# A change to a kernel

A Trainium2 kernel in Tile. Each change is traced through the code before it is run; then its result is given, and at the end why.

## The inputs

From the reference program:

~~~python
kernel_name = 'mk_xattn_seq_d1_seqx_r4_95ed9b'
~~~

The reference program's inputs, by name, type and shape:

~~~text
x: float32 [4, 512, 512]
ctx_2048: float32 [4, 512, 512]
mask_BxS2_bf1: bool [4, 512]
L0_xattn_ln1_w: float32 [512]
L0_xattn_ln1_b: float32 [512]
L0_xattn_q_w: float32 [512, 512]
L0_xattn_q_b: float32 [512]
L0_xattn_k_w: float32 [512, 512]
L0_xattn_k_b: float32 [512]
L0_xattn_v_w: float32 [512, 512]
L0_xattn_v_b: float32 [512]
L0_xattn_cproj_w: float32 [512, 512]
L0_xattn_cproj_b: float32 [512]
L0_xattn_ln2_w: float32 [512]
L0_xattn_ln2_b: float32 [512]
L0_xattn_fc_w: float32 [512, 2048]
L0_xattn_fc_b: float32 [2048]
L0_xattn_proj_w: float32 [2048, 512]
L0_xattn_proj_b: float32 [512]
~~~

## The kernel

This version passes the check below.

~~~python
from contextlib import ExitStack
import numpy as np
import concourse.bass as bass
import concourse.tile as tile
from concourse import mybir
from concourse.bass import ts
from concourse.masks import make_identity
from concourse._compat import with_exitstack
F32 = mybir.dt.float32
U8 = mybir.dt.uint8
AF = mybir.ActivationFunctionType
ALU = mybir.AluOpType
PSUM = bass.MemoryType.PSUM
FMAX = float(np.finfo(np.float32).max)
EPS = 1e-5
P = 128
B, L, D, H = 4, 512, 512, 16
HD = D // H
INNER = 4 * D
NT = L // P
ND = D // P
NG = ND
HG = H // NG
NF = INNER // P
NQ = 4
FQ = NF // NQ
NI = P // HD
NW = B * NG
AHEAD = 3
LAG = 4
ON_PE = (0, 3, 6)
WARM = 14
PW = 2 * NT * HG * HD
LN1W, LN1B, QB, KB, LN2W, LN2B, FCB = 0, 4, 8, 12, 16, 20, 24
NVEC = 24 + NF
@with_exitstack
def xattn_block(ctx: ExitStack, tc: tile.TileContext, x, encT, mask, q_w, k_w, v_w, c_w, fc_w, p_w, vecs, rows, out):
    nc = tc.nc
    scale = float(np.float32(1.0) / np.sqrt(HD).astype(np.float32))
    const = ctx.enter_context(tc.tile_pool(name="const", bufs=1))
    one = ctx.enter_context(tc.tile_pool(name="one", bufs=1))
    two = ctx.enter_context(tc.tile_pool(name="two", bufs=2))
    kqp = ctx.enter_context(tc.tile_pool(name="kqp", bufs=4))
    five = ctx.enter_context(tc.tile_pool(name="five", bufs=5))
    six = ctx.enter_context(tc.tile_pool(name="six", bufs=6))
    tiles = ctx.enter_context(tc.tile_pool(name="tiles", bufs=4))
    small = ctx.enter_context(tc.tile_pool(name="small", bufs=4))
    ps_sc = ctx.enter_context(tc.tile_pool(name="ps_sc", bufs=1, space=PSUM))
    ps_acc = ctx.enter_context(tc.tile_pool(name="ps_acc", bufs=4, space=PSUM))
    ctx.enter_context(tc.manual_schedule())
    ident = const.tile([P, P], F32, tag="ident", name="ident")
    vec = const.tile([P, NVEC], F32, tag="vec", name="vec")
    row = const.tile([P, 3, D], F32, tag="row", name="row")
    m8 = const.tile([P, B, L], U8, tag="m8", name="m8")
    nhalf = const.tile([P, NT], F32, tag="nhalf", name="nhalf")
    wc = const.tile([P, ND, D], F32, tag="wc", name="wc")
    S = {}
    def acc_tile(name):
        return ps_acc.tile([P, D], F32, tag="acc", name=name)
    def ln_stat(key, t, src):
        if t == 0:
            S["mv", key] = small.tile([P, NT, 2], F32, tag="mv", name=f"mv{key[0]}_{key[1]}")
        st = small.tile([P, 6], F32, tag="st", name=f"st{key[0]}_{key[1]}_{t}")
        nc.vector.bn_stats(st, src)
        nc.vector.bn_aggr(S["mv", key][:, t, :], st)
    def ln_rs(key):
        ve = small.tile([P, NT], F32, tag="ve", name=f"ve{key[0]}_{key[1]}")
        nc.gpsimd.tensor_scalar(ve, S["mv", key][:, :, 1], EPS, 1.0, ALU.add, ALU.mult)
        rs = small.tile([P, NT], F32, tag="rs", name=f"rs{key[0]}_{key[1]}")
        nc.gpsimd.tensor_tensor(rs, ve, nhalf, ALU.pow)
        S["rs", key] = rs
    def ln_norm(key, t, dst, src):
        nc.vector.tensor_scalar(
            dst, src, S["mv", key][:, t, 0:1], S["rs", key][:, t : t + 1], ALU.subtract, ALU.mult
        )
    def ln_turn(key, d, xn, dst):
        w, bi = (LN1W, LN1B) if key[0] == 1 else (LN2W, LN2B)
        tp = acc_tile(f"tp{key[0]}_{key[1]}_{d}")
        for t in range(NT):
            nc.tensor.transpose(tp[:, ts(t, P)], xn[t][:, ts(d, P)], ident)
        wd, bd = vec[:, w + d : w + d + 1], vec[:, bi + d : bi + d + 1]
        if d % 2:
            nc.vector.tensor_scalar(dst[:, d, :], tp, wd, bd, ALU.mult, ALU.add)
        else:
            nc.scalar.activation(dst[:, d, :], tp, AF.Identity, bias=bd, scale=wd)
    def queue(b):
        return nc.gpsimd if b else nc.sync
    def load_enc(b):
        S["eT", b] = one.tile([P, ND, L], F32, tag="encT", name=f"encT_{b}")
        for d in range(ND):
            queue(b).dma_start(out=S["eT", b][:, d, :], in_=encT[b, ts(d, P), :])
    def load_x(b):
        S["xn", b] = [tiles.tile([P, D], F32, tag="xn", name=f"xn1_{b}_{t}") for t in range(NT)]
        for t in range(NT):
            queue(b).dma_start(out=S["xn", b][t], in_=x[b, ts(t, P), :])
    def ln1(b):
        xn = S["xn", b]
        for t in range(NT):
            ln_stat((1, b), t, xn[t])
        ln_rs((1, b))
        for t in range(NT):
            ln_norm((1, b), t, xn[t], xn[t])
    def ln1_turn(b, d):
        if d == 0:
            S["xT", b] = one.tile([P, ND, L], F32, tag="xT", name=f"xT_{b}")
        ln_turn((1, b), d, S["xn", b], S["xT", b])
    def make_mb(b):
        mb = one.tile([P, L], F32, tag="mb", name=f"mb_{b}")
        nc.vector.tensor_scalar(mb, m8[:, b, :], 0.0, FMAX, ALU.is_equal, ALU.mult)
        S["mb", b] = mb
    def load_w(w, queue=nc.gpsimd, names=("wk", "wq", "wv")):
        g = w % NG
        for n, src in (("wk", k_w), ("wq", q_w), ("wv", v_w)):
            if n in names:
                S[n, w] = two.tile([P, ND, P], F32, tag=n, name=f"{n}_{w}")
                queue.dma_start(out=S[n, w], in_=src[:, g, :, :])
    def prep_k(w):
        b, g = divmod(w, NG)
        kT = kqp.tile([P, L], F32, tag="kT", name=f"kT_{w}")
        acc = acc_tile(f"acck_{w}")
        for d in range(ND):
            nc.tensor.matmul(acc, S["wk", w][:, d, :], S["eT", b][:, d, :], start=(d == 0), stop=(d == ND - 1))
        nc.scalar.activation(kT, acc, AF.Identity, bias=vec[:, KB + g : KB + g + 1], scale=1.0)
        S["kT", w] = kT
    def prep_q(w):
        b, g = divmod(w, NG)
        qT = kqp.tile([P, L], F32, tag="qT", name=f"qT_{w}")
        acc = acc_tile(f"accq_{w}")
        for d in range(ND):
            nc.tensor.matmul(acc, S["wq", w][:, d, :], S["xT", b][:, d, :], start=(d == 0), stop=(d == ND - 1))
        nc.vector.tensor_scalar(qT, acc, vec[:, QB + g : QB + g + 1], -scale, ALU.add, ALU.mult)
        S["qT", w] = qT
    def prep_v(w):
        b, g = divmod(w, NG)
        v = five.tile([P, NT, P], F32, tag="v", name=f"v_{w}")
        acc = acc_tile(f"accv_{w}")
        for t in range(NT):
            for d in range(ND):
                nc.tensor.matmul(
                    acc[:, ts(t, P)], S["eT", b][:, d, ts(t, P)], S["wv", w][:, d, :],
                    start=(d == 0), stop=(d == ND - 1),
                )
        bias = row[:, 0, ts(g, P)]
        nc.vector.tensor_tensor(
            v, acc.rearrange("p (t f) -> p t f", t=NT), bias[:, None, :].broadcast_to([P, NT, P]), ALU.add
        )
        S["v", w] = v
    def scores(w, qt):
        if qt == 0:
            S["sums", w] = small.tile([P, NT, HG], F32, tag="sums", name=f"sums_{w}")
        qT, kT, sums = S["qT", w], S["kT", w], S["sums", w]
        sc = ps_sc.tile([P, HG, L], F32, tag="sc", name=f"sc_{w}_{qt}")
        for h in range(HG):
            r = slice(h * HD, (h + 1) * HD)
            nc.tensor.matmul(sc[:, h, :], qT[r, ts(qt, P)], kT[r, :], start=True, stop=True)
        ps = []
        for h in range(HG):
            s = six.tile([P, L], F32, tag="s", name=f"s_{w}_{qt}_{h}")
            mn = small.tile([P, 1], F32, tag="mn", name=f"mn_{w}_{qt}_{h}")
            nc.vector.tensor_tensor_reduce(
                out=s, in0=sc[:, h, :], in1=S["mb", w // NG], scale=1.0, scalar=FMAX,
                op0=ALU.add, op1=ALU.min, accum_out=mn,
            )
            nc.scalar.activation(s, s, AF.Exp, bias=mn, scale=-1.0, accum_out=sums[:, qt, h : h + 1])
            ps.append(s)
        S["ps", w, qt] = ps
    def turn(w, qt):
        half, q = divmod(qt, 2)
        if 2 * w + half in ON_PE:
            if q == 0:
                S["pT", w, half] = two.tile([P, 2, NT, HG, P], F32, tag="tb", name=f"pT_{w}_{half}")
            for h in range(HG):
                tp = acc_tile(f"tpp_{w}_{qt}_{h}")
                for t in range(NT):
                    nc.tensor.transpose(tp[:, ts(t, P)], S["ps", w, qt][h][:, ts(t, P)], ident)
                o = S["pT", w, half][:, q, :, h, :]
                if h % 2:
                    nc.vector.tensor_copy(o, tp.rearrange("p (t q) -> p t q", t=NT))
                else:
                    nc.scalar.copy(o, tp.rearrange("p (t q) -> p t q", t=NT))
            return
        if q == 0:
            S["tb", w, half] = two.tile([P, NI, PW + 2 * HD], F32, tag="tb", name=f"tb_{w}_{half}")
        tb = S["tb", w, half]
        tv = tb[:, :, :PW].rearrange("p j (a t h q) -> p a h t j q", a=2, t=NT, h=HG)
        for h in range(HG):
            nc.vector.transpose(tv[:, q, h], S["ps", w, qt][h])
        rs = two.tile([P, HG], F32, tag="rsq", name=f"rsq_{w}_{qt}")
        nc.vector.reciprocal(rs, S["sums", w][:, qt, :])
        rr = two.tile([P, HG, HD], F32, tag="rrq", name=f"rrq_{w}_{qt}")
        nc.vector.tensor_copy(rr, rs[:, :, None].broadcast_to([P, HG, HD]))
        nc.vector.transpose(tb[:, :, PW + q * HD : PW + (q + 1) * HD], rr.rearrange("p h d -> p (h d)"))
        if q == 0:
            return
        pT = one.tile([P, NI, PW + 2 * HD], F32, tag="pT", name=f"pT_{w}_{half}")
        for d in range(NI):
            for i in (0, 2, 1, 3):
                j = (i + d) % NI
                nc.sync.dma_start(out=pT[ts(j, HD), i], in_=tb[ts(i, HD), j])
        S["pT", w, half] = pT
    def over_sums(w, half):
        if 2 * w + half not in ON_PE:
            return
        rs = small.tile([P, 2 * HG], F32, tag="rsum", name=f"rsum_{w}_{half}")
        nc.vector.reciprocal(rs, S["sums", w][:, 2 * half : 2 * half + 2, :].rearrange("p t h -> p (t h)"))
        rr = one.tile([P, 2 * HG, HD], F32, tag="rr", name=f"rr_{w}_{half}")
        nc.vector.tensor_copy(rr, rs[:, :, None].broadcast_to([P, 2 * HG, HD]))
        S["rr", w, half] = rr.rearrange("p a d -> p (a d)")
    def turn_sums(w, half):
        if 2 * w + half not in ON_PE:
            return
        tp = acc_tile(f"tpr_{w}_{half}")
        for q in range(2):
            nc.tensor.transpose(tp[:, ts(q, P)], S["rr", w, half][:, ts(q, P)], ident)
        rb = one.tile([P, 2 * P], F32, tag="rb", name=f"rb_{w}_{half}")
        nc.scalar.copy(rb, tp[:, : 2 * P])
        S["rb", w, half] = rb
    def attend(w, half):
        b, g = divmod(w, NG)
        if g == 0 and half == 0:
            S["oT", b] = one.tile([P, NG, L], F32, tag="oT", name=f"oT_{b}")
        v, pT = S["v", w], S["pT", w, half]
        on_pe = 2 * w + half in ON_PE
        av = acc_tile(f"av_{w}_{half}")
        o = S["oT", b][:, g, ts(half, 2 * P)]
        if on_pe:
            shape, kw = "p (a q) -> p a q", dict(a=2)
            p = [[pT[:, :, t, h, :] for h in range(HG)] for t in range(NT)]
            r = S["rb", w, half].rearrange(shape, **kw)
        else:
            shape, kw = "p (a i q) -> p a i q", dict(a=2, i=NI)
            pv = pT[:, :, :PW].rearrange("p i (a t h q) -> p t h a i q", a=2, t=NT, h=HG)
            p = [[pv[:, t, h] for h in range(HG)] for t in range(NT)]
            r = pT[:, :, PW:].rearrange("p i (a q) -> p a i q", a=2)
        for t in range(NT):
            for h in range(HG):
                nc.tensor.matmul(
                    av[ts(h, HD), : 2 * P].rearrange(shape, **kw), v[:, t, ts(h, HD)], p[t][h],
                    start=(t == 0), stop=(t == NT - 1),
                )
        nc.vector.tensor_tensor(o.rearrange(shape, **kw), av[:, : 2 * P].rearrange(shape, **kw), r, ALU.mult)
    def load_hid(b, ts_):
        for t in ts_:
            S["hid", b, t] = six.tile([P, D], F32, tag="hid", name=f"hid_{b}_{t}")
            nc.gpsimd.dma_start(out=S["hid", b, t], in_=x[b, ts(t, P), :])
        for t in ts_:
            nc.gpsimd.tensor_tensor(S["hid", b, t], S["hid", b, t], row[:, 1, :], ALU.add)
    def cproj(b, t):
        acc = acc_tile(f"accc_{b}_{t}")
        for g in range(NG):
            nc.tensor.matmul(acc, S["oT", b][:, g, ts(t, P)], wc[:, g, :], start=(g == 0), stop=(g == NG - 1))
        h = S["hid", b, t]
        nc.vector.tensor_tensor(h, acc, h, ALU.add)
        ln_stat((2, b), t, h)
    def ln2(b):
        for f in range(FQ - 1):
            load_fc(b, f)
        ln_rs((2, b))
        S["yn", b] = [tiles.tile([P, D], F32, tag="xn", name=f"xn2_{b}_{t}") for t in range(NT)]
        for t in range(NT):
            h = S["hid", b, t]
            ln_norm((2, b), t, S["yn", b][t], h)
            nc.gpsimd.tensor_tensor(h, h, row[:, 2, :], ALU.add)
    def ln2_turn(b, d):
        if d == 0:
            S["yT", b] = one.tile([P, ND, L], F32, tag="yT", name=f"yT_{b}")
        ln_turn((2, b), d, S["yn", b], S["yT", b])
    def load_fc(b, f):
        S["fw", b, f] = tiles.tile([P, ND, P], F32, tag="fw", name=f"fw_{b}_{f}")
        nc.gpsimd.dma_start(out=S["fw", b, f], in_=fc_w[:, f, :, :])
    def load_p(b, f):
        S["pw", b, f] = tiles.tile([P, D], F32, tag="pw", name=f"pw_{b}_{f}")
        nc.gpsimd.dma_start(out=S["pw", b, f], in_=p_w[ts(f, P), :])
    def fc(b, f):
        q, k = divmod(f, FQ)
        if f + FQ - 1 < NF:
            load_fc(b, f + FQ - 1)
        if k == 0:
            S["gT", b, q] = two.tile([P, FQ, L], F32, tag="gT", name=f"gT_{b}_{q}")
        acc = acc_tile(f"accf_{b}_{f}")
        for d in range(ND):
            nc.tensor.matmul(acc, S["fw", b, f][:, d, :], S["yT", b][:, d, :], start=(d == 0), stop=(d == ND - 1))
        nc.scalar.activation(
            S["gT", b, q][:, k, :], acc, AF.Gelu_apprx_tanh, bias=vec[:, FCB + f : FCB + f + 1], scale=1.0
        )
        if q == 0:
            load_p(b, f)
    def proj(b, q, t):
        acc = acc_tile(f"accp_{b}_{q}_{t}")
        for k in range(FQ):
            nc.tensor.matmul(
                acc, S["gT", b, q][:, k, ts(t, P)], S["pw", b, q * FQ + k], start=(k == 0), stop=(k == FQ - 1)
            )
        h = S["hid", b, t]
        nc.vector.tensor_tensor(h, acc, h, ALU.add)
        if q == NQ - 1:
            nc.sync.dma_start(out=out[b, ts(t, P), :], in_=h)
        elif t == NT - 1:
            for k in range(FQ):
                load_p(b, (q + 1) * FQ + k)
    CHAIN, TURN = 3.4, 0.5
    def do(fn):
        return [(0.0, fn)]
    def A(w):
        if w >= NW:
            return []
        return do(lambda: load_w(w + 1) if w + 1 < NW else None) + [
            (CHAIN, lambda: prep_k(w)),
            (CHAIN, lambda: prep_q(w)),
            (CHAIN, lambda: prep_v(w)),
        ]
    def C(b):
        return [(CHAIN, lambda t=t: cproj(b, t)) for t in range(NT)]
    def turns1(b):
        return [(TURN, lambda d=d: ln1_turn(b, d)) for d in range(ND)]
    def turns2(b):
        return [(TURN, lambda d=d: ln2_turn(b, d)) for d in range(ND)]
    def FC(b, q):
        return [(CHAIN, lambda f=f: fc(b, f)) for f in range(q * FQ, (q + 1) * FQ)]
    def PJ(b, q):
        return [(CHAIN, lambda t=t: proj(b, q, t)) for t in range(NT)]
    def inputs(b):
        return do(lambda: load_x(b)), do(lambda: ln1(b)), turns1(b), do(lambda: load_enc(b))
    def run(work, budget=None):
        spent = 0.0
        while work and (budget is None or spent + work[0][0] / 2 <= budget):
            cost, fn = work.pop(0)
            fn()
            spent += cost
        return spent
    load_w(0, nc.sync, ("wk",))
    nc.scalar.dma_start(out=vec, in_=vecs)
    make_identity(nc, ident)
    nc.gpsimd.memset(nhalf, -0.5)
    load_enc(0)
    load_w(0, nc.sync, ("wv",))
    load_x(0)
    load_w(0, nc.sync, ("wq",))
    warm = acc_tile("warm")
    for _ in range(WARM):
        nc.tensor.matmul(warm[:, :P], ident, ident, start=True, stop=True)
    nc.sync.dma_start(out=row, in_=rows[None, :, :].broadcast_to([P, 3, D]))
    nc.sync.dma_start(out=m8, in_=mask[None, :, :].broadcast_to([P, B, L]))
    load_w(1)
    ln1(0)
    prep_k(0)
    prep_v(0)
    prep_k(1)
    prep_v(1)
    run(turns1(0))
    make_mb(0)
    prep_q(0)
    first = [[] for _ in range(NW)]
    later = [[] for _ in range(NW)]
    x1, x2, x3, x4 = inputs(1)
    first[0] = do(lambda: load_w(2)) + [(CHAIN, lambda: prep_q(1))] + x1 + A(2) + A(3)[:2]
    first[1] = x2 + [(CHAIN, lambda: prep_q(3))] + x3 + A(3)[-1:] + x4
    later[1] = A(4)
    first[2] = A(5)
    first[3] = A(6)
    for b in range(1, B):
        w = b * NG
        p = b - 1
        x1, x2, x3, x4 = inputs(b + 1) if b + 1 < B else ([], [], [], [])
        lo, hi = (do(lambda p=p, r=r: load_hid(p, r)) for r in ((0, 1), (2, 3)))
        a3 = A(w + AHEAD)
        p3 = PJ(b - 2, 3) if b > 1 else []
        first[w - 1] += x1
        if b + 1 < B:
            first[w] = x2 + lo + a3[:-1] + p3 + x3 + hi + a3[-1:] + x4
            p3 = []
        else:
            first[w] = lo + a3[:-1] + p3[:2] + hi + a3[-1:]
            p3 = p3[2:]
        later[w] = C(p)
        a3 = A(w + 1 + AHEAD) or p3
        first[w + 1] = do(lambda p=p: ln2(p)) + a3[:-1] + turns2(p) + a3[-1:] + FC(p, 0) + FC(p, 1)
        first[w + 2] = A(w + 2 + AHEAD) + PJ(p, 0) + FC(p, 2)
        f3 = FC(p, 3)
        first[w + 3] = A(w + 3 + AHEAD) + PJ(p, 1) + f3[:2]
        if b + 1 < B:
            first[w + 3] += PJ(p, 2) + f3[2:]
    nc.gpsimd.dma_start(out=wc, in_=c_w)
    for w in range(NW):
        if w and w % NG == 0:
            make_mb(w // NG)
        work, rest = first[w], later[w]
        share = sum(c for c, _ in work + rest) / NT
        due = 0.0
        for qt in range(NT):
            u = w * NT + qt
            ready = u >= LAG and u % 2 == 0
            at = divmod((u - LAG) // 2, 2)
            if ready:
                turn_sums(*at)
            scores(w, qt)
            if ready:
                attend(*at)
            if qt == 2:
                work, rest = work + rest, []
            due += share / 2
            due -= run(work, due)
            turn(w, qt)
            if u % 2 == 1:
                over_sums(w, qt // 2)
            due += share / 2
            due -= run(work, due)
        run(work + rest)
    b = B - 1
    p2, p3 = PJ(b - 1, 2), PJ(b - 1, 3)
    run(p2[:2])
    turn_sums(NW - 1, 0)
    attend(NW - 1, 0)
    run(p2[2:] + f3[2:])
    turn_sums(NW - 1, 1)
    attend(NW - 1, 1)
    load_hid(b, (0, 1))
    run(p3[:2])
    load_hid(b, (2, 3))
    run(C(b))
    ln2(b)
    run(p3[2:])
    run(turns2(b))
    f3 = FC(b, 3)
    run(FC(b, 0) + FC(b, 1) + PJ(b, 0) + FC(b, 2) + PJ(b, 1) + f3[:2] + PJ(b, 2) + f3[2:] + PJ(b, 3))
def kernel(**inputs):
    import concourse.bacc as bacc
    from concourse.bass_utils import run_bass_kernel_spmd
    a = {k.replace("L0_xattn_", ""): np.ascontiguousarray(v) for k, v in inputs.items()}
    def chunks(v):
        return v.reshape(-1, P).T
    def by_partition(w):
        return np.ascontiguousarray(w.reshape(-1, P, w.shape[1]).transpose(1, 0, 2))
    def by_chunk(w):
        return np.ascontiguousarray(w.reshape(-1, P, w.shape[1] // P, P).transpose(1, 2, 0, 3))
    arrays = {
        "x": a["x"],
        "encT": np.ascontiguousarray(a["ctx_2048"].transpose(0, 2, 1)),
        "mask": a["mask_BxS2_bf1"].view(np.uint8),
        "q_w": by_chunk(a["q_w"]),
        "k_w": by_chunk(a["k_w"]),
        "v_w": by_chunk(a["v_w"]),
        "c_w": by_partition(a["cproj_w"]),
        "fc_w": by_chunk(a["fc_w"]),
        "p_w": a["proj_w"],
        "vecs": np.ascontiguousarray(
            np.concatenate([chunks(a[n]) for n in ("ln1_w", "ln1_b", "q_b", "k_b", "ln2_w", "ln2_b", "fc_b")], axis=1)
        ),
        "rows": np.stack([a["v_b"], a["cproj_b"], a["proj_b"]]),
    }
    arrays = {f"{n}_dram": v for n, v in arrays.items()}
    nc = bacc.Bacc("TRN2", target_bir_lowering=False, num_devices=1)
    args = [
        nc.dram_tensor(n, v.shape, mybir.dt.from_np(v.dtype), kind="ExternalInput").ap() for n, v in arrays.items()
    ]
    args.append(nc.dram_tensor("out_dram", (B, L, D), F32, kind="ExternalOutput").ap())
    with tile.TileContext(nc) as tc:
        xattn_block(tc, *args)
    r = run_bass_kernel_spmd(nc, [arrays], core_ids=[0])
    return r.results[0]["out_dram"]
~~~

## The check

Each version is built for the chip and then run in the instruction-level simulator with its race detector on. The run must end, and the outputs must be finite and agree with the reference within bounds. A version can fail by a data race, a semaphore race, a deadlock, NaN or inf, wrong values, a read of memory that it has not written, or a refusal by the build. The simulator fills memory that was never written with NaN and refuses most reads of bytes that still belong to an earlier tile. Tile gives a tile its slot at its first write; tiles of one tag take their slots in the order in which the code first writes them, while other ready work may be reordered; a deadlock over slots is found when the kernel is built.

## Change 1, to the kernel above

~~~diff
--- before.py
+++ after.py
@@ -353,8 +353,8 @@
     first = [[] for _ in range(NW)]
     later = [[] for _ in range(NW)]
     x1, x2, x3, x4 = inputs(1)
-    first[0] = do(lambda: load_w(2)) + [(CHAIN, lambda: prep_q(1))] + x1 + A(2) + A(3)[:2]
-    first[1] = x2 + [(CHAIN, lambda: prep_q(3))] + x3 + A(3)[-1:] + x4
+    first[0] = do(lambda: load_w(2)) + [(CHAIN, lambda: prep_q(1))] + x1 + A(2)
+    first[1] = x2 + A(3) + x3 + x4
     later[1] = A(4)
     first[2] = A(5)
     first[3] = A(6)
@@ -370,11 +370,10 @@
             first[w] = x2 + lo + a3[:-1] + p3 + x3 + hi + a3[-1:] + x4
             p3 = []
         else:
-            first[w] = lo + a3[:-1] + p3[:2] + hi + a3[-1:]
-            p3 = p3[2:]
+            first[w] = lo + a3 + hi
         later[w] = C(p)
         a3 = A(w + 1 + AHEAD) or p3
-        first[w + 1] = do(lambda p=p: ln2(p)) + a3[:-1] + turns2(p) + a3[-1:] + FC(p, 0) + FC(p, 1)
+        first[w + 1] = do(lambda p=p: ln2(p)) + a3[:3] + turns2(p) + a3[3:] + FC(p, 0) + FC(p, 1)
         first[w + 2] = A(w + 2 + AHEAD) + PJ(p, 0) + FC(p, 2)
         f3 = FC(p, 3)
         first[w + 3] = A(w + 3 + AHEAD) + PJ(p, 1) + f3[:2]
@@ -394,12 +393,15 @@
             if ready:
                 turn_sums(*at)
             scores(w, qt)
-            if ready:
+            late = w >= NG
+            if ready and not late:
+                attend(*at)
+            due += share / 2
+            due -= run(work, due)
+            if ready and late:
                 attend(*at)
             if qt == 2:
                 work, rest = work + rest, []
-            due += share / 2
-            due -= run(work, due)
             turn(w, qt)
             if u % 2 == 1:
                 over_sums(w, qt // 2)
@@ -408,10 +410,10 @@
         run(work + rest)
     b = B - 1
     p2, p3 = PJ(b - 1, 2), PJ(b - 1, 3)
-    run(p2[:2])
+    run(p2[:1])
     turn_sums(NW - 1, 0)
     attend(NW - 1, 0)
-    run(p2[2:] + f3[2:])
+    run(p2[1:] + f3[2:])
     turn_sums(NW - 1, 1)
     attend(NW - 1, 1)
     load_hid(b, (0, 1))
~~~

### Trace

1. Diff in order.
 - `first[0]`/`first[1]`: the slice `A(3)[:2]` (load_w(4), prep_k(3)) moves from window 0 to window 1, ahead of prep_q(3) and prep_v(3). Tags wk/wq/wv (2), kT/qT (4), v (5), xT and encT (1).
 - The `else` branch of the b loop (b=3, w=12): `p3[:2]` is taken out of `first[12]`, and p3 stays whole. Tags hid (6), acc (4), pw (4), gT (2).
 - `first[w + 1]`: the split becomes `a3[:3]` / `a3[3:]` around turns2.
 - Main loop: for w >= 4, attend moves behind the first `run`, and the `qt == 2` merge moves behind both. Tags av/acc, oT (1), pT (1), rb (1).
 - Epilogue: `p2[:2]`/`p2[2:]` becomes `p2[:1]`/`p2[1:]`.

2. First windows. Window 0 now runs load_w(2), prep_q(1), load_x(1), load_w(3), prep_k/q/v(2). wk_2, wq_2 and wv_2 take the slots of set 0, whose readers prep_k(0), prep_v(0), prep_q(0) are all before the loop. Set 3 replaces set 1 after prep_q(1). Window 1 runs ln1(1), load_w(4) (set 2 is finished), then prep_k(3), prep_q(3), prep_v(3), turns1(1), load_enc(1). Does xT_1 or encT_1 replace data still needed? prep_q(3) is the last reader of xT_0 and prep_v(3) the last of encT_0, and both are ahead. kT_3 and qT_3 are the fourth tiles, so no release is needed. Both exist before scores(3,0). This hunk closes.

3. Merge and late attend. Window 4: u=16 attends (3,0), and u=18 attends (3,1), since (18-4)//2=7 gives divmod(7,2)=(3,1). C(0) as a whole needs all of oT_0. In the new order at qt=2, `run(work, due)` sees `work` without `rest`, then attend(3,1), then `work, rest = work + rest, []`. C(0) therefore still follows attend(3,1). oT_1 is first written by attend(4,0) at u=20, after `run(work + rest)` ended window 4 with every cproj(0,t).

4. Does the later attend starve a slot? pT has one buffer: the DMAs for unit k+1 are traced at u=2k+3 and wait on the sync queue for attend(k), at u=2k+4. They sit on SP, while attend(k) is PE and DVE work that does not need them. The inserted run holds preps, ln1, ln2, turns1, turns2, FC, PJ and load work, none of which reads pT_{k+1}. tb_{k+2} is first written by the turn at u=2k+4, still after attend(k). For v: prep_v(w+3) takes the slot of v_{w-2}, whose last reader is attend(w-2,1) at u=4w-2, in window w-1. That is before. kT_{w+3} takes kT_{w-1}, last read by scores(w-1,3), also before. Unit 6, (3,0), has its rb_3_0 written by turn_sums before the run and read by attend after it, with no other rb between. This hunk closes.

5. `a3[:3]`/`a3[3:]`. For b=1 and 2, A(w+4) has four entries, so `[:3]` equals `[:-1]` and `[3:]` equals `[-1:]`: no change. For b=3, A(16) is `[]`, so `a3 = A(w + 1 + AHEAD) or p3` is p3, now four entries proj(1,3,0..3) where two remained before. Thus `first[13]` = ln2(2), proj(1,3,0..2), turns2(2), proj(1,3,3), FC(2,0), FC(2,1).

6. Who frees hid slots now? load_hid writes `S["hid", b, t] = six.tile(... tag="hid")`, six slots. The last use of hid_b_t is `nc.vector.tensor_tensor(h, acc, h, ALU.add)` and the output DMA in proj(b,3,t). At b=2 the list is `x2 + lo + a3[:-1] + p3 + x3 + hi`: in window 8, hid_1_0 and hid_1_1 join hid_0_0..3 (six live), then proj(0,3,0..3) frees four, then hi loads hid_1_2 and hid_1_3. Sound, and unchanged.

7. Window 12, b=3, p=2. Before it, hid_1_0..3 are live: proj(1,0..2,t) ran in windows 10 and 11, and proj(1,3,t) is only in p3. `first[12] = lo + a3 + hi`. lo takes hid_2_0 and hid_2_1, so six of six are held. a3 = A(15) frees no hid. hi then runs load_hid(2,(2,3)): hid_2_2 needs a seventh tile's place. The old line ran proj(1,3,0) and proj(1,3,1) just ahead of hi, freeing exactly two. Now nothing frees one before hi.

8. Could the wait simply be long, as with pT in step 4? hid_2_2's DMA waits for a release of hid_1_0, which comes after the DVE add of proj(1,3,0). That add is traced in window 13, behind later[12] = C(2). cproj(2,2) traces on DVE `nc.vector.tensor_tensor(h, acc, h, ALU.add)` with h = hid_2_2, then bn_stats on it. The Trainium skill (TensorE and PSUM pages) says VectorE's queue is strict FIFO. So under the traced order, DVE waits at cproj(2,2) for hid_2_2, hid_2_2 waits for hid_1_0, and hid_1_0 waits for a later DVE instruction. In contrast to pT, the releasing work sits behind the blocked consumer on one engine.

9. Does reordering break the loop? `tc.manual_schedule()` is entered, so the code's order stands as the schedule. Moreover the gpsimd stream is held at the hid_2_2 DMA: its later additions and the fw loads in ln2(2) stand behind it, and ln2(2) needs the statistics of cproj(2,2), (2,3). No other hid release exists: hid_2_0 and hid_2_1 live until proj(2,3,t). The printed lines do not show what the scheduler could hoist if it were free to, so a small doubt remains there.

10. Epilogue. p2 splits one and three. proj(2,2,0..3) still precede p3 = PJ(2,3), and f3[2:] still follows all of p2. load_hid(3,(0,1)) meets four live plus two, run(p3[:2]) frees two, then load_hid(3,(2,3)). Here the same guard is still present, which confirms the count of step 7.

11. Weighing. The queue changes, late attend and epilogue close by order and slot counts. The one fault is the hid tag in window 12: six live tiles, a seventh requested, and its release placed behind its own consumer. Nothing is overwritten, since the slot is waited for. The forecast is a cycle over slots, found when the kernel is built, before any values exist.

Verdict before the run: it deadlocks (chance of passing: 4 in 100).

### Result

The version deadlocked.

~~~text
DeadlockException: Deadlock detected!
Tile hid_2_2_4117 (needed by I-4118, InstDMACopy from kernel.py::245) is waiting for a slot of tag 'hid' of pool 'six' (bufs=6); all of that tag's slots are held by hid_1_0_2688, hid_1_1_2690, hid_1_2_2863, hid_1_3_2865, hid_2_0_4003, hid_2_1_4005.
Tile av_12_0_4315 (needed by I-4316, InstMatmult from kernel.py::237) is waiting for a slot of tag 'acc' of pool 'ps_acc' (bufs=4); all of that tag's slots are held by accc_2_2_4212, accc_2_3_4247, accp_1_3_0_4300, accp_1_3_1_4307.
If the tiles on a line above must be live at the same time, raise bufs= for their tag or give some of them another tag.
  line 459, in kernel: with tile.TileContext(nc) as tc:
~~~

## Trying a fix

Step 7 found this fault: hid_2_2, the copy at line 245, meets six holders, hid_1_0 to hid_1_3 and hid_2_0, hid_2_1, in window 12. The acc line follows from it. Two releases ahead of hi would serve; cproj(2,2) needs hid_2_2, so delaying hi cannot.

~~~diff
--- before.py
+++ after.py
@@ -371,5 +371,6 @@
             p3 = []
         else:
-            first[w] = lo + a3 + hi
+            first[w] = lo + a3 + p3[:2] + hi
+            p3 = p3[2:]
         later[w] = C(p)
         a3 = A(w + 1 + AHEAD) or p3
~~~

proj(1,3,0) and proj(1,3,1) free two of six hid slots before hi asks for two. Their output DMAs may queue on SP behind pT copies that wait for attend(11,1), but that attend needs no hid tile and C(2) follows it. Window 13 then holds proj(1,3,2) and proj(1,3,3), both before turns2 and FC(2,0), so gT and pw order holds. The remaining risk is a fault in the late attend that the deadlock hid. Chance of passing: 92 in 100.

The patched version passed the check.

The run confirms that two releases ahead of `hi` cure the fault for the check; it was not run on a chip. proj(1,3,0) and proj(1,3,1) return to window 12. They are the only two entries that the change had moved out of it, so that postponement is given up whole, while the other edits stay. The late attend and the epilogue split passed with the rest, but no run tested either alone.

## Why change 1 failed

The rule is a count at each first write: a tile of a full tag waits for a release, and that release must not depend on the tile. It comes from `bufs=6` and the order kept by `tc.manual_schedule()`. Before the change, `p3[:2]` stood between `lo` and `hi` and supplied both releases. The message names no blocked add, but its second line lists accp_1_3_0 as held, and the reader of that tile is the add of proj(1,3,0). That fits an add held behind cproj(2,2) in VectorE's order.

On a chip. The build stops while the instructions are being ordered, so no program exists and nothing reaches a chip.

The trace in hindsight. Steps 7 and 8 decided the case and hold: the slot count, then the release placed behind its blocked consumer.

Step 9 left a doubt about what the scheduler could hoist; the result settles that nothing rescued this order. The trace did not count `acc` slots, so the message's second line went unforeseen, though it follows from the same block. Step 4 weighed the sync queue for `pT` alone and left out the output DMAs of proj(b,3,t), which share it and on which a `hid` release also waits. The patched version keeps the other edits and passes, which agrees with the closures in steps 2 to 4 and 10.

To carry over. When deferred work is moved between windows of a manually ordered kernel, count the live tiles of each tag it releases at every later allocation. Then check that the release which each allocation waits for does not depend on the waiting tile, whether through data or by standing in one engine's order behind work that needs the tile.
